# A change to a kernel

A Trainium2 kernel in raw Bass. Each change is traced through the code before it is run; then its result is given, and at the end why.

## The inputs

From the reference program:

~~~python
kernel_name = 'mk_adj_ffn_d1_adj_r2_02df37'
~~~

The reference program's inputs, by name, type and shape:

~~~text
x: float32 [128, 128, 256]
adj: float32 [128, 128, 128]
L0_gnn_Wv: float32 [256, 256]
L0_gnn_bv: float32 [256]
L0_gnn_aw: float32 [512, 1]
L0_gnn_ab: float32 [1]
L0_gnn_Wk: float32 [3, 256, 256]
L0_gnn_bk: float32 [3, 256]
L0_ffn_switch_w: float32 [16, 256]
L0_ffn_switch_b: float32 [16]
L0_ffn_expert_w: float32 [16, 256, 256]
L0_ffn_expert_b: float32 [16, 256]
~~~

## The kernel

This version passes the check below. Parts that the changes do not touch are left out, as marked.

~~~python
from contextlib import ExitStack
import concourse.bass as bass
from concourse import mybir
P = 128
ALU = mybir.AluOpType
ACT = mybir.ActivationFunctionType
F32 = mybir.dt.float32
F32R = mybir.dt.float32r
BF16 = mybir.dt.bfloat16
U32 = mybir.dt.uint32
I32 = mybir.dt.int32
AX_X = mybir.AxisListType.X
# ... lines 13 to 16 left out
BODY = 16
G = 4
FILL_AT = 1
NOWHERE = 1.0e6
LAG_X1 = 2
# ... lines 22 to 27 left out
FIRST_STEP = 4
LAG_TILE = 16
LOADED = 16
def graph_then_experts(nc, x, adj, WvT, bv, aw, ab, Wk, bk, swT, sb_, ewT, eb, out):
    B, N, D = x.shape
    KT = D // P
    E = swT.shape[1]
# ... lines 35 to 40 left out
    ROW = D + 4
    NMR, RSTD, PROB, TOKEN = D, D + 1, D + 2, D + 3
# ... lines 43 to 45 left out
    RB, RI, RY = 4, 8, 8
    EPP = 2
    NB = BODY // G
    NG = B // G
    WOVEN = B + 1 - FIRST_STEP * G - LAG_TILE
    STEPPED = (NG - FIRST_STEP) * G
    LASTS = 2 * E - 1
# ... lines 53 to 59 stand in the diff
        def psum(name):
            return ctx.enter_context(nc.psum_tensor(name, [P, 512], F32))
        def sem(name):
            return ctx.enter_context(nc.semaphore(name))
        ps_z0 = [psum("ps_z0a"), psum("ps_z0b")]
        ps_z12 = [psum("ps_z12a"), psum("ps_z12b")]
        ps_xt = psum("ps_xt")
        ps_t = psum("ps_t")
        ps_lg = [psum("ps_lga"), psum("ps_lgb")]
        ps_set = ps_lg[1]
        ps_log, ps_tile = ps_lg
        ps_bx = [*ps_z12, ps_tile]
        ps_by = ps_z0
        ident = sb("ident", [P, P])
# ... lines 74 to 80 stand in the diff
        lent = sb("lent", [P, RY, D])
        wvt = lent[:, 4:4 + KT, :]
        awt = sb("awt", [P, 2, KT])
        bvt = sb("bvt", [P, KT])
        bvb = lent[:, 6, :].rearrange("p (t m) -> p t m", t=KT)
        abt = sb("abt", [P, 1])
# ... lines 87 to 91 left out
        w12h = sb("w12h", [P, KT, 2 * D], F32R)
        w12l = sb("w12l", [P, KT, 2 * D], F32R)
        lent_w = sb("lent_w", [P, KT * W0C])
        w0r = lent_w[:].rearrange("p (t d) -> p t d", t=KT)
        w0h = sb("w0h", [P, KT, W0C], F32R)
        w0l = sb("w0l", [P, KT, W0C], F32R)
# ... lines 98 to 108 stand in the diff
        xin = sb("xin", [P, BODY, D])
        ain = sb("ain", [P, BODY, N])
        rows = sb("rows", [P, BODY, ROW])
        rin = sb("rin", [P, RI, ROW])
        od = sb("od", [P, 2 * G, D])
        st1 = sb("st1", [P, 2, 6])
# ... lines 115 to 120 left out
        xth = sb("xth", [P, RB, D], F32R)
        xtl = sb("xtl", [P, RB, D], F32R)
# ... lines 123 to 157 left out
        tab_row = sb("tab_row", [P, NT], U32)
        tab_exp = sb("tab_exp", [P, NT], U32)
# ... lines 160 to 181 left out
        d_w12 = sem("d_w12")
        d_w0 = sem("d_w0")
        d_bk = sem("d_bk")
        d_r = sem("d_r")
        s_w12l = sem("s_w12l")
        s_w0l = sem("s_w0l")
# ... lines 188 to 196 stand in the diff
        d_fill = sem("d_fill")
        d_scat = [sem(f"d_scat{q}") for q in range(NB)]
        d_out = [sem(f"d_out{q}") for q in range(2)]
        s_fill = sem("s_fill")
        s_passed = sem("s_passed")
        s_pc = sem("s_pc")
# ... lines 203 to 228 left out
        s_x1 = sem("s_x1")
# ... lines 230 to 248 left out
        s_odw = sem("s_odw")
# ... lines 250 to 253 left out
        s_tab = sem("s_tab")
        d_row = [sem(f"d_row{r}") for r in range(RI)]
# ... lines 256 to 259 left out
        b_y = sem("b_y")
# ... lines 261 to 272 left out
        def valid(it, rel):
            return not isinstance(it, int) or 0 <= it * BODY + rel < B
        def ge(eng, s, value):
            if not isinstance(value, int) or value > 0:
                eng.wait_ge(s, value)
        def alone(eng):
            eng.sem_inc(s_passed, 1)
# ... lines 280 to 285 left out
        def step_of(i):
            return min(i // G, STEPPED // G) + 1
# ... lines 288 to 290 left out
        IT, G30, G31 = PASSES - 1, BODY - 2 * G, BODY - G
        OUT_LEFT = B - LAG_OUT + 1
        fill = rin[:, RI - 1, :]
        ewh_f = ewh[:].rearrange("p e t f -> p (e t f)")
        ewl_f = ewl[:].rearrange("p e t f -> p (e t f)")
# ... lines 296 to 305 left out
        def _(sp):
# ... lines 307 to 309 left out
            def load(c, q):
                sp.dma_start(xin[:, q * G:(q + 1) * G, :], xd[c]).then_inc(d_x[q], 16)
                sp.dma_start(ain[:, q * G:(q + 1) * G, :], ad[c]).then_inc(d_a[q], 16)
            def load_expert(e):
                if e >= EPP:
                    sp.wait_ge(s_ewl, (e - EPP + 1) * KT)
                sp.dma_start(ewr[:, e % EPP], ewT[e].rearrange("(t p) f -> p t f", p=P)).then_inc(d_ew[e % EPP], 16)
            sp.dma_start(xin[:, 0:G, :], xd[0]).then_inc(d_x[0], 16)
            sp.dma_start(wvt, WvT.rearrange("(t p) d -> p t d", p=P)).then_inc(d_v, 16)
            sp.dma_start(awt[:], aw.rearrange("p (h t) -> p h t", h=2)).then_inc(d_v, 16)
            sp.dma_start(bvt[:], bv).then_inc(d_v, 16)
            sp.dma_start(abt[:], ab.rearrange("(a o) -> a o", a=1).to_broadcast([P, 1])).then_inc(d_v, 16)
            sp.dma_start(xin[:, G:2 * G, :], xd[1]).then_inc(d_x[1], 16)
            sp.dma_start(ain[:, 0:G, :], ad[0]).then_inc(d_a[0], 16)
            sp.dma_start(swb[:], sb_.rearrange("(a o) -> a o", a=1).to_broadcast([P, E])).then_inc(d_r, 16)
# ... lines 325 to 343 stand in the diff
                sp.dma_start(outd[c], od[:, par * G:(par + 1) * G, :]).then_inc(d_out[par], 16)
            def load_tile(i):
                if i >= RI:
                    sp.wait_ge(b_fin, i - RI + 1)
                first = sp.value_load(tab_row[0:1, i:i + 1], min_val=0, max_val=TOP)
                sp.dma_start(rin[:, i % RI, :], rowbuf[bass.ds(first, P, E), :]).then_inc(d_row[i % RI], 16)
            def load_step(c):
                sp.wait_ge(d_scat[c % NB], 16 * G * (c // NB + 1))
                if c == FIRST_STEP:
                    sp.wait_ge(d_fill, 16)
                if c >= FIRST_STEP:
                    sp.wait_ge(s_tab, c - FIRST_STEP + 1)
                    for i in range((c - FIRST_STEP) * G, (c - FIRST_STEP + 1) * G):
                        load_tile(i)
            for c in range(NG + 1):
# ... lines 359 to 362 left out
                if 2 * c + 3 < E:
                    load_expert(2 * c + 3)
                if c + NB < NG:
                    sp.wait_ge(s_x1, (c + 1) * G)
                    load(c + NB, c % NB)
# ... lines 368 to 374 stand in the diff
            load_step(NG - 1)
            store(NG - 1)
            sp.wait_ge(s_tab, NG - FIRST_STEP + 1)
            for i in range(STEPPED, NT):
                load_tile(i)
            for par in range(2):
                sp.wait_ge(d_out[par], 16 * (B // G // 2))
            for r in range(RY):
                sp.wait_ge(b_sc[r], 16 * len(range(r, NT, RY)))
        @block.gpsimd
        def _(pool):
            pool.memset(fill, 0.0).then_inc(s_pc, 1)
            pool.wait_ge(s_pc, 1)
            pool.memset(rin[:, RI - 1, TOKEN:ROW], NOWHERE).then_inc(s_fill, 1)
            pool.memset(onesf[:], 1.0).then_inc(s_pc, 1)
            pool.memset(steps_bf[:], float(E)).then_inc(s_pc, 1)
# ... lines 391 to 399 stand in the diff
                               base=0, channel_multiplier=-1).then_inc(s_pc, 1)
            pool.iota(rev[:], pattern=[[0, G], [-1, E]], base=E, channel_multiplier=0,
                      allow_small_or_imprecise_dtypes=True).then_inc(s_pc, 1)
            pool.iota(pos[:, 1, G * E:(G + 1) * E], pattern=[[1, E]], base=0, channel_multiplier=0,
                      allow_small_or_imprecise_dtypes=True).then_inc(s_pc, 1)
            pool.iota(rows[:, 0:G, TOKEN], pattern=[[P, G]], base=0, channel_multiplier=1,
                      allow_small_or_imprecise_dtypes=True).then_inc(s_tok, 1)
            def slot_fn(it, k):
                g = k + LEAD_X0
                if valid(it, g):
                    q = g // G % 2
                    if g % G == 0:
                        pool.wait_ge(s_ve1, bat(it, g) + 1)
                        pool.tensor_tensor(r1[:, q, :], ve1[:, q, :], mhalf[:], ALU.pow).then_inc(s_r1, 1)
                        pool.wait_ge(s_r1, bat(it, g) + 1)
                    ge(pool, s_x0t, it * BODY + g - 1)
# ... lines 416 to 424 stand in the diff
                g = k - LAG_X1 - G
                if g % G == 0 and valid(it, g):
                    row_factors(it, g)
                g = k - LAG_OUT
                if valid(it, g):
                    if it * BODY + g == 0:
                        pool.wait_ge(d_fill, 16)
                        alone(pool)
# ... lines 433 to 435 left out
            def row_factors(it, g):
                r = g % BODY
                pool.wait_ge(s_ve2, bat(it, g) + 1)
                pool.tensor_tensor(rows[:, r:r + G, RSTD], ve2[:, g // G % 2, :], mhalf[:],
                                   ALU.pow).then_inc(s_r2, 1)
            def tokens(it, g):
                r = g % BODY
                pool.wait_ge(s_slot, bat(it, g) + 1)
                if bat(it, g) > 0:
                    pool.wait_ge(s_tok, bat(it, g))
                    alone(pool)
                    rp = (r - G) % BODY
                    pool.tensor_scalar(rows[:, r:r + G, TOKEN], rows[:, rp:rp + G, TOKEN],
                                       float(G * P), None, ALU.add).then_inc(s_tok, 1)
                pool.wait_ge(s_tok, bat(it, g) + 1)
                alone(pool)
            def row_scatter(it, g):
                r = g % BODY
                i = g // G % 2 * G + g % G
                pool.indirect_dma_start(
# ... lines 456 to 461 stand in the diff
                    if i == 0:
                        for b in range(c):
                            pool.wait_ge(d_out[b % 2], 16 * (b // 2 + 1))
                    pool.wait_ge(d_out[c % 2], 16 * (c // 2 + 1))
                pool.wait_ge(b_fin, i + 1)
                pool.indirect_dma_start(
                    out=out.rearrange("g n d -> (g n) d"),
                    out_offset=bass.IndirectOffsetOnAxis(ap=tok[:, i % RY:i % RY + 1], axis=0),
# ... lines 470 to 482 left out
            pool.memset(start[:], 0.0).then_inc(s_tk, 1)
            pool.memset(kept[:], 0.0).then_inc(s_tk, 1)
            pool.memset(step_u[:], 0.0).then_inc(s_tk, 1)
            pool.wait_ge(s_tk, 9)
            pool.iota(step_u[:, :, E - 1], pattern=[[TILE_U, LASTS]], base=TILE_U, channel_multiplier=0,
# ... lines 488 to 495 stand in the diff
            row_scatter(IT, G30)
            row_factors(IT, G31)
            for g in range(G30 + 1, G31):
                row_scatter(IT, g)
            tokens(IT, G31)
            for g in range(G31, BODY):
                row_scatter(IT, g)
            for i in range(WOVEN - 1, NT):
                scatter(i)
        @block.scalar
        def _(act):
# ... lines 507 to 509 left out
            act.wait_ge(s_pc, 2)
            act.activation(e1[:, 0, 0:1], onesf[:, 0:1], ACT.Exp)
            act.dma_start(w0r[:, :, 0:D], Wk[0].rearrange("(t p) d -> p t d", p=P)).then_inc(d_w0, 16)
            def slot_fn(it, k):
                g = k + LEAD_XT
                gx = k - LAG_XFT
                if it == 0 and k == FILL_AT:
                    act.wait_ge(s_fill, 1)
                    act.dma_start(rowbuf[0:E * P].rearrange("(p o) r -> p o r", o=E),
                                  fill.rearrange("p (o r) -> p o r", o=1).to_broadcast([P, E, ROW])).then_inc(d_fill, 16)
                if valid(it, g):
                    act.wait_ge(s_x0t, it * BODY + g + 1)
                    act.copy(xth[:, g % 2, :], ps_xt[:, 0:D]).then_inc(s_x0h, 1)
# ... lines 523 to 538 left out
                if valid(it, g):
                    act.wait_ge(s_st, it * BODY + g + 1)
                    ge(act, s_em, it * BODY + g - 1)
                    act.activation(e1[:, g % 2, :], ps_t[:, 0:P], ACT.Exp, bias=svs[:, g % 2, 1:2])
                    act.activation(e2[:, g % 2, :], ps_t[:, 0:P], ACT.Exp, bias=svs[:, g % 2, 2:3],
# ... lines 544 to 546 left out
                g = k - LAG_X1 - G + 1
                if g % G == 0 and valid(it, g):
                    row_moments(it, g)
                g = k + LEAD_STATS - G
                if g % G == 0 and valid(it, g):
# ... lines 552 to 554 left out
                    act.add(ve1[:, q, :], mv1[:, q * G:(q + 1) * G, 1], EPS).then_inc(s_ve1, 1)
# ... lines 556 to 559 left out
                if m is not None:
                    act.wait_ge(d_ew[m // KT % EPP], 16 * (m // KT // EPP + 1))
                    act.copy(piece(ewh_f, m), staged(m)).then_inc(s_ewh, 1)
# ... lines 563 to 568 left out
            def default_rows(it, g):
                b2 = g // G % 2
                j = g % G
                if j == 0:
                    act.wait_ge(s_slot, bat(it, g) + 1)
                    ge(act, d_out[b2], 16 * (bat(it, g) // 2))
                act.activation(od[:, b2 * G + j, :], rows[:, g % BODY, 0:D], ACT.Identity,
                               bias=oc[:, b2, j:j + 1], scale=oa[:, b2, j:j + 1]).then_inc(s_odw, 1)
            def row_moments(it, g):
                q = g // G % 2
                act.wait_ge(s_mv2, it * BODY + g + G)
                act.mul(nm2[:, q, :], mv2[:, q * G:(q + 1) * G, 0], -1.0)
                act.add(ve2[:, q, :], mv2[:, q * G:(q + 1) * G, 1], EPS).then_inc(s_ve2, 1)
# ... lines 582 to 584 left out
            def norm(i):
                act.wait_ge(d_row[i % RI], 16 * (i // RI + 1))
                ge(act, b_xt, before_in(i) + 1)
                if i == WOVEN:
                    act.wait_ge(s_x0t, B)
                act.activation(x0[:, xr(i), :], rin[:, i % RI, 0:D], ACT.Identity, bias=rin[:, i % RI, NMR:NMR + 1],
                               scale=rin[:, i % RI, RSTD:RSTD + 1]).then_inc(b_xf, 1)
            def high(i):
                act.wait_ge(b_xt, i + 1)
                src = ps_tile if i < WOVEN else ps_bx[i % 3]
                act.copy(xth[:, xr(i), :], src[:, 0:D]).then_inc(b_hi, 1)
            def tile(i):
                if i + 1 < NT:
                    high(i + 1)
                if i + 2 < NT:
# ... lines 600 to 610 left out
            row_moments(IT, G31)
# ... lines 612 to 615 left out
            for i in range(WOVEN, NT):
# ... lines 617 to 621 left out
        def _(dve):
# ... lines 623 to 627 left out
            def remainders():
                for kt in range(KT):
                    dve.wait_ge(s_wh, kt + 1)
                    dve.tensor_tensor(w12l[:, kt, :], w12r[:, kt, :], w12h[:, kt, :].bitcast(F32),
                                      ALU.subtract).then_inc(s_w12l, 1)
            def attention_columns():
# ... lines 634 to 638 left out
                link(dve.tensor_scalar(w0r[:, :, D + 2], w0r[:, :, D + 1], SLOPE, None, ALU.mult))
                link(dve.tensor_copy(w0h[:], w0r))
                dve.tensor_tensor(w0l[:], w0r, w0h[:].bitcast(F32), ALU.subtract).then_inc(s_w0l, 1)
                link(dve.tensor_tensor(csum[:, 0:1], cjs[:, 0:1], cjs[:, 1:2], ALU.add))
                link(dve.tensor_tensor(cvec[:, 1:2], csum[:, 0:1], abt[:], ALU.add))
                link(dve.tensor_scalar(cvec[:, 2:3], cvec[:, 1:2], SLOPE, None, ALU.mult))
            def hop_biases():
                dve.wait_ge(d_bk, 16)
# ... lines 647 to 659 stand in the diff
                def step(lag):
                    c, rest = divmod(it * BODY + k - lag, G)
                    return c if rest == 0 and FIRST_STEP <= c < NG - 1 else None
                counts, chooses = step(LAG_ROUTE + 3), step(LAG_ROUTE + 4)
                names, advances = step(LAG_ROUTE + 5), step(LAG_ROUTE + 6)
                gr = k - LAG_ROUTE
                gp = gr - 1
                routes = gr % G == 0 and valid(it, gr)
                places = gp % G == 0 and valid(it, gp)
                gf = gp - 1
                completes = gf % G == 0 and valid(it, gf)
                g = k - LAG_X1
                if valid(it, g):
                    biased_sum(it, g)
# ... lines 674 to 682 stand in the diff
                    sum_probs(it, gp)
                if completes:
                    norm_field(it, gf)
                g = k + LEAD_XT
                if valid(it, g):
                    dve.wait_ge(s_x0h, n(g))
                    if valid(it, k - LAG_XFT):
                        dve.wait_ge(s_xfe, n(k - LAG_XFT))
                    dve.tensor_tensor(xtl[:, g % 2, :], ps_xt[:, 0:D], xth[:, g % 2, :].bitcast(F32),
                                      ALU.subtract).then_inc(s_x0l, 1)
# ... lines 693 to 699 left out
                    advanced(advances)
                if it * BODY + k == 2:
                    centred()
                if routes:
                    add_bias(it, gr)
                if places:
# ... lines 706 to 714 stand in the diff
                    whole_tiles(counts)
                g = k
                if valid(it, g):
                    dve.wait_ge(s_z0, n(g))
                    dve.tensor_tensor(svs[:, g % 2, :], ps_z0[g % 2][:, D:W0C], cvec[:], ALU.add).then_inc(s_sv, 1)
                if counts is not None:
                    running(counts)
                if chooses is not None:
                    tile_rows(chooses)
                if names is not None:
                    reached(names)
                if routes:
# ... lines 727 to 735 stand in the diff
                if counts is not None:
                    starts(counts)
                    passed(counts)
                if names is not None:
                    limits(names)
# ... lines 741 to 749 left out
                i = woven(it, k)
                if i is not None:
                    low(i)
                m = piece_at(it, k)
                if m is not None:
# ... lines 755 to 760 stand in the diff
                    first_candidate(it, gr)
                g = k
                c = g % 2
                if valid(it, g):
                    dve.wait_ge(s_e, n(g))
# ... lines 766 to 770 left out
                if valid(it, g):
                    dve.wait_ge(s_em, n(g))
                    if g % G == 0:
                        dve.wait_ge(d_a[g // G], 16 * it + 16)
                    dve.tensor_tensor_reduce(al[:, c, :], ain[:, g % BODY, :], em[:, c, :], 1.0, ROW_EPS,
# ... lines 776 to 781 stand in the diff
                if places:
                    own_rows(it, gp)
# ... lines 784 to 790 stand in the diff
                dve.bn_stats(st1[:, g % 2, :], xin[:, g % BODY, :]).then_inc(s_st1, 1)
            def input_moments(it, g):
                dve.wait_ge(s_st1, it * BODY + g + 1)
                alone(dve)
                dve.bn_aggr(mv1[:, g % (2 * G), :], st1[:, g % 2, :]).then_inc(s_mv1, 1)
# ... lines 796 to 812 stand in the diff
            def row_moments(it, g):
                dve.wait_ge(s_st2, it * BODY + g + 1)
                alone(dve)
                dve.bn_aggr(mv2[:, g % (2 * G), :], st2[:, g % 2, :]).then_inc(s_mv2, 1)
            NRO = 11
            def over_experts(v):
                return v.rearrange("p (g o) -> p g o", o=1).to_broadcast([P, G, E])
            def per_expert(v):
                return v.rearrange("p (g e) -> p g e", e=E)
            def centred():
                dve.wait_ge(s_sws, 1)
                dve.scalar_tensor_tensor(
                    swc[:], ps_log[:, 2 * G * E:2 * G * E + E].rearrange("p (o e) -> p o e", o=1)
                    .to_broadcast([P, KT, E]), -1.0 / D, sw[:], ALU.mult, ALU.add).then_inc(s_swc, 1)
            def scaled_logits(it, g):
# ... lines 828 to 831 left out
                dve.tensor_tensor(lg[:], per_expert(ps_log[:, g // G % 2 * G * E:(g // G % 2 + 1) * G * E]),
                                  over_experts(rows[:, r:r + G, RSTD]), ALU.mult).then_inc(s_lgr, 1)
            def add_bias(it, g):
# ... lines 835 to 838 left out
                dve.tensor_tensor(lg[:], lg[:], swb[:].rearrange("p (o e) -> p o e", o=1).to_broadcast([P, G, E]),
                                  ALU.add).then_inc(s_lgb, 1)
# ... lines 841 to 843 left out
            def differences(it, g):
                dve.wait_ge(s_ro, bat(it, g) * NRO + 1)
                dve.tensor_tensor(df[:], lg[:], over_experts(mx[:]), ALU.subtract).then_inc(s_df, 1)
            def candidates(it, g):
                dve.wait_ge(s_df, bat(it, g) + 1)
                dve.scalar_tensor_tensor(wr[:], df[:], 0.0, rev[:], ALU.is_equal, ALU.mult).then_inc(s_ro, 1)
# ... lines 850 to 855 left out
            def sum_probs(it, g):
                dve.wait_ge(s_ex, bat(it, g) + 1)
                dve.tensor_reduce(sx[:], ex[:], AX_X, ALU.add).then_inc(s_ro, 1)
            def probability(it, g):
                r = g % BODY
                dve.wait_ge(s_ro, bat(it, g) * NRO + 4)
                dve.reciprocal(rows[:, r:r + G, PROB], sx[:]).then_inc(s_ro, 1)
            def positions(it, g):
                b2 = g // G % 2
                dve.wait_ge(s_pre, bat(it, g) + 1)
                if not isinstance(it, int) or g + it * BODY > 0:
                    dve.wait_ge(s_pos, bat(it, g))
                dve.tensor_tensor(
                    per_expert(pos[:, b2, :]), per_expert(ps_t[:, 2 * P:2 * P + (G + 1) * E]),
                    pos[:, 1 - b2, G * E:(G + 1) * E].rearrange("p (o e) -> p o e", o=1)
                    .to_broadcast([P, G + 1, E]), ALU.add).then_inc(s_pos, 1)
            def own_positions(it, g):
# ... lines 873 to 875 left out
                dve.tensor_tensor(sel[:], oh[:, b2], per_expert(pos[:, b2, 0:G * E]), ALU.mult).then_inc(s_ro, 1)
            def own_rows(it, g):
                dve.wait_ge(s_ro, bat(it, g) * NRO + 6)
                dve.tensor_reduce(slot[:], sel[:], AX_X, ALU.add).then_inc(s_ro, 1)
            def fields(it, g):
                r = g % BODY
                return bat(it, g), g // G % 2, r, rows[:, r:r + G, :]
            def norm_field(it, g):
                b, b2, r, f = fields(it, g)
                dve.wait_ge(s_r2, b + 1)
                dve.tensor_tensor(f[:, :, NMR], nm2[:, b2, :], f[:, :, RSTD], ALU.mult).then_inc(s_ro, 1)
            def dropped(it, g):
                b, b2, r, f = fields(it, g)
                dve.wait_ge(s_ro, b * NRO + 7)
                dve.tensor_scalar(far[:], slot[:], float(E * CAP), NOWHERE, ALU.is_ge, ALU.mult).then_inc(s_ro, 1)
                dve.tensor_tensor(pr[:], f[:, :, PROB], f[:, :, RSTD], ALU.mult).then_inc(s_ro, 1)
            def default_factors(it, g):
                b, b2, r, f = fields(it, g)
                ge(dve, s_odw, it * BODY + g - G)
                dve.wait_ge(s_ro, b * NRO + 8)
                dve.tensor_tensor(oc[:, b2, :], f[:, :, PROB], f[:, :, NMR], ALU.mult).then_inc(s_ro, 1)
                dve.wait_ge(s_ro, b * NRO + 10)
                dve.tensor_scalar(oa[:, b2, :], pr[:], 1.0, None, ALU.add)
            def row_of_token(it, g):
                b, b2, r, f = fields(it, g)
                ge(dve, d_scat[(r // G - 2) % NB], it * 16 * G + 16 * G * ((g // G - 2) // NB + 1))
                dve.scalar_tensor_tensor(idx[:, b2 * G:(b2 + 1) * G], far[:], float(E * P), slot[:], ALU.add,
                                         ALU.add).then_inc(s_slot, 1)
            NPK = 12
            def by_tile(v, n):
                return v.rearrange("p (t o) -> p t o", o=1).to_broadcast([P, n, E])
            def by_expert(v, n):
                return v.rearrange("p (o e) -> p o e", o=1).to_broadcast([P, n, E])
# ... lines 909 to 912 left out
            def backlog(c):
# ... lines 914 to 918 left out
                dve.scalar_tensor_tensor(left[:], count_of(c), float(TOP), done[:], ALU.min,
                                         ALU.subtract).then_inc(s_pick, 1)
# ... lines 921 to 923 left out
            def running(c):
                after(c, 2)
                dve.tensor_tensor_scan(upto[:], ones_e[:], full[:], 0.0, ALU.mult, ALU.add).then_inc(s_pick, 1)
            def starts(c):
                after(c, 3)
                dve.tensor_tensor(start[:, 0:E], done[:], upto[:, 0:E], ALU.subtract).then_inc(s_pick, 1)
# ... lines 930 to 932 left out
            def rises(c):
                after(c, 4)
                dve.tensor_tensor(rise[:], start[:, 0:E], start[:, 1:1 + E], ALU.subtract).then_inc(s_pick, 1)
            def steps(c):
                after(c, 6)
                dve.tensor_tensor(pick[:, 0:G, :], step_u[:, 0:G, :], by_expert(rise[:], G),
                                  ALU.add).then_inc(s_pick, 1)
            def picked(c):
                after(c, 7)
                dve.tensor_tensor(pick[:, 0:G, :], pick[:, 0:G, :], past[:, 0:G, :], ALU.mult).then_inc(s_pick, 1)
            def tile_rows(c):
                after(c, 8)
                i = (c - FIRST_STEP) * G
                with nc.allow_low_precision(reason="whole numbers, summed in float32 and below 2**24"):
                    dve.tensor_reduce(tab_row[:, i:i + G], pick[:, 0:G, :], AX_X, ALU.add).then_inc(s_pick, 1)
            def tile_experts(c):
                after(c, 9)
                i = (c - FIRST_STEP) * G
                dve.tensor_scalar(tab_exp[:, i:i + G], tab_row[:, i:i + G], E - 1, None,
                                  ALU.bitwise_and).then_inc(s_tab, 1)
            def reached(c):
                dve.scalar_tensor_tensor(want[:], start[:, 0:E], float(G * TILE_U), done[:], ALU.add,
                                         ALU.max).then_inc(s_pick, 1)
            def limits(c):
                dve.tensor_tensor(have[:], full[:, 1:1 + E], done[:], ALU.add).then_inc(s_pick, 1)
# ... lines 958 to 974 left out
            def last_tiles(turn):
# ... lines 976 to 979 left out
                if turn == 0:
                    after(NG, 0)
                    link(1, dve.scalar_tensor_tensor(left[:], count, float(TOP), done[:], ALU.min, ALU.subtract))
                    link(2, dve.tensor_scalar(left[:], left[:], float(TILE_U - E), None, ALU.add))
                    link(3, dve.tensor_scalar(full[:, 1:1 + E], left[:], -TILE_U, None, ALU.bitwise_and))
                    link(4, dve.tensor_tensor_scan(upto[:], ones_e[:], full[:], 0.0, ALU.mult, ALU.add))
                if turn == 1:
                    link(5, dve.tensor_tensor(start[:, 0:E], done[:], upto[:, 0:E], ALU.subtract))
                    link(6, dve.tensor_tensor(rise[:], start[:, 0:E], start[:, 1:1 + E], ALU.subtract))
                    link(7, dve.tensor_tensor(past, by_expert(upto[:, 1:1 + E], LASTS), by_tile(nth[:], LASTS),
                                              ALU.is_gt))
                if turn == 2:
                    link(8, dve.tensor_tensor(pick, step_u[:], by_expert(rise[:], LASTS), ALU.add))
                    link(9, dve.tensor_tensor(pick, pick, past, ALU.mult))
                if turn == 3:
                    link(10, dve.tensor_reduce(base[:], pick, AX_X, ALU.add))
                    link(11, dve.tensor_tensor(kept[:, 0:E], count, most[:], ALU.min))
                    link(12, dve.tensor_tensor(fall[:], kept[:, 0:E], kept[:, 1:1 + E], ALU.subtract))
                if turn == 4:
                    link(13, dve.tensor_tensor(pick, past, by_expert(fall[:], LASTS), ALU.mult))
                    link(14, dve.tensor_reduce(stop[:], pick, AX_X, ALU.add))
                if turn == 5:
                    link(15, dve.tensor_tensor(tab_row[:, STEPPED:NT], base[:], stop[:], ALU.min))
                    link(16, dve.tensor_tensor(over[:], base[:], stop[:], ALU.subtract))
# ... lines 1004 to 1018 stand in the diff
                else:
                    dve.tensor_tensor(tok[:, c:c + 1], rin[:, r, TOKEN:ROW], mask[:, i - STEPPED:i - STEPPED + 1],
                                      ALU.max)
                dve.scalar_tensor_tensor(yo[:, c, :], src, rin[:, r, PROB:PROB + 1],
                                         rin[:, r, 0:D], ALU.mult, ALU.add).then_inc(b_fin, 1)
            def tile(i):
# ... lines 1025 to 1031 stand in the diff
            for t in range(KT):
                link(dve.tensor_scalar(bvb[:, t, :], onesf[:], bvt[:, t:t + 1], None, ALU.mult))
            remainders()
            for k in range(-LEAD_STATS + G + 1, 0):
                slot_fn(0, k)
            attention_columns()
# ... lines 1038 to 1042 left out
            hop_biases()
            phase_a(dve, slot_fn, 1, 1)
            c = NG - 2
            norm_field(IT, G30)
            dropped(IT, G30)
            default_factors(IT, G30)
# ... lines 1049 to 1055 stand in the diff
            backlog(c)
            whole_tiles(c)
            running(c)
            low(WOVEN)
            starts(c)
            passed(c)
# ... lines 1062 to 1088 left out
            for i in range(WOVEN + 2, NT):
# ... lines 1090 to 1093 left out
        def _(pe):
# ... lines 1095 to 1099 left out
            def product(psum_out, part, lhs_h, lhs_l, rhs_h, rhs_l, start=False, stop=False):
                return pe.matmul(psum_out, lhs_l if part == 2 else lhs_h, rhs_l if part == 1 else rhs_h,
                                 start=start, stop=stop, skip_group_check=True)
            PARTS = [(part, t) for part in range(3) for t in range(KT)]
            def slot_fn(it, k):
# ... lines 1105 to 1107 left out
                def times_w(psum_out, w_h, w_l, steps, stop):
                    for part, t in steps:
                        ts = slice(t * P, (t + 1) * P)
                        mm = product(psum_out, part, xth[:, c, ts], xtl[:, c, ts], w_h[:, t, :], w_l[:, t, :],
                                     start=(part == 0 and t == 0), stop=stop and (part, t) == PARTS[-1])
                    return mm
# ... lines 1114 to 1121 left out
                if valid(it, g):
                    pe.wait_ge(s_x0, n(g))
                    for t in range(KT):
                        mm = pe.transpose(ps_xt[:, t * P:(t + 1) * P], x0[:, g % 2, t * P:(t + 1) * P], ident[:])
                    mm.then_inc(s_x0t, 1)
                if valid(it, k):
# ... lines 1128 to 1132 left out
                    times_w(ps_z12[c][:], w12h, w12l, PARTS[:3], False)
# ... lines 1134 to 1141 left out
                if valid(it, k):
                    if valid(it, k - 2):
                        pe.wait_ge(s_hb, n(k - 2))
                    if it * BODY + k == 0:
                        pe.wait_ge(s_w0l, 1)
                    times_w(ps_z0[c][:, 0:W0C], w0h, w0l, PARTS, True).then_inc(s_z0, 1)
                if valid(it, g):
                    pe.wait_ge(s_tte, n(g))
                    pe.wait_ge(s_z2, n(g))
                    pe.matmul(ps_z12[d][:, D:2 * D], tt[:, d, :], z2[:, d, :], start=False, stop=True,
                              skip_group_check=True).then_inc(s_tz2, 1)
# ... lines 1153 to 1158 left out
                if valid(it, k):
                    if it * BODY + k == 0:
                        pe.wait_ge(s_w12l, KT)
                    times_w(ps_z12[c][:], w12h, w12l, PARTS[3:4], False)
                    pe.wait_ge(s_sv, n(k))
                    pe.transpose(ps_t[:, 0:P], svs[:, c, 0:1].to_broadcast([P, P]), ident[:]).then_inc(s_st, 1)
                    times_w(ps_z12[c][:], w12h, w12l, PARTS[4:], True).then_inc(s_z12, 1)
                if valid(it, gx):
                    logits(it, gx)
                if valid(it, g):
                    pe.wait_ge(s_z1, n(g))
                    pe.matmul(ps_z0[d][:, 0:D], tt[:, d, :], z1[:, d, :], start=False, stop=True,
                              skip_group_check=True).then_inc(s_tz1, 1)
                if it * BODY + k == 1:
                    pe.wait_ge(d_r, 32)
                    for t in range(KT):
                        mm = pe.matmul(ps_log[:, 2 * G * E:2 * G * E + E], onesf[:], sw[:, t, :],
                                       start=(t == 0), stop=(t == KT - 1))
                    mm.then_inc(s_sws, 1)
# ... lines 1178 to 1182 left out
            def turned_rows(it, g):
                ge(pe, s_xfe, it * BODY + g)
                pe.wait_ge(s_x1, it * BODY + g + 1)
                for t in range(KT):
                    mm = pe.transpose(ps_xt[:, D + t * P:D + (t + 1) * P], rows[:, g % BODY, t * P:(t + 1) * P],
                                      ident[:])
                mm.then_inc(s_xft, 1)
            def logits(it, g):
# ... lines 1191 to 1195 left out
                if j == 0:
                    ge(pe, s_lgr, bat(it, g))
                for t in range(KT):
                    mm = pe.matmul(ps_log[:, (b2 * G + j) * E:(b2 * G + j + 1) * E], xft[:, t * P:(t + 1) * P],
                                   swc[:, t, :], start=(t == 0), stop=(t == KT - 1), skip_group_check=True)
                if j == G - 1:
                    mm.then_inc(s_log, 1)
            def counts(it, g, alone_in_bank):
# ... lines 1204 to 1208 left out
                for sh in range(1, G + 1):
                    pe.matmul(ps_t[:, o + sh * E:o + (G + 1) * E], steps_bf[:], ohf[:, 0:(G + 1 - sh) * E],
                              start=(sh == 1), stop=False, skip_group_check=True)
                pe.matmul(ps_t[:, o:o + G * E], before_bf[:], ohf, start=False, stop=True,
                          skip_group_check=True).then_inc(s_pre, 1)
            def turn(i):
                if i < WOVEN:
                    ge(pe, b_fin, i)
# ... lines 1217 to 1224 left out
                for t in range(KT):
                    mm = pe.transpose(dst[:, t * P:(t + 1) * P], x0[:, xr(i), t * P:(t + 1) * P], ident[:])
                mm.then_inc(b_xt, 1)
            at = {}
            def experts_of(i, m):
                pe.wait_ge(s_tab, step_of(i))
                _, at_i = nc.values_load_multi_w_load_instructions(
                    tab_exp[0:1, i:i + m], [mybir.EngineType.PE], min_val=0, max_val=E - 1)
                for j in range(m):
# ... lines 1234 to 1240 stand in the diff
                if i >= WOVEN + 2:
                    pe.wait_ge(b_fin, i - 1)
                if i < WOVEN:
                    experts_of(i, 1)
                e = at.pop(i)
                pe.wait_ge(b_lo, i + 1)
                y = ps_tile[:, D:2 * D] if i < WOVEN else ps_by[i % 2][:, 0:D]
                c = xr(i)
# ... lines 1249 to 1258 stand in the diff
                    experts_of(i + 1, G)
                if i + 1 >= STEPPED and (i + 1 - STEPPED) % LOADED == 0:
                    experts_of(i + 1, min(LOADED, NT - i - 1))
                if i + 2 < NT:
                    turn(i + 2)
            slot_fn(0, -LEAD_XT)
            pe.wait_ge(s_vc, KT)
            for t in range(KT):
                mm = pe.matmul(ps_set[:, 2 * KT:2 * KT + 2], bvb[:, t, :], awt[:, :, t],
                               start=(t == 0), stop=(t == KT - 1))
            mm.then_inc(s_pe0, 1)
# ... lines 1270 to 1272 left out
            experts_of(WOVEN, G - WOVEN % G)
# ... lines 1274 to 1279 left out
            for i in range(WOVEN + 2, NT):
                tile(i)
def kernel(x, adj, L0_gnn_Wv, L0_gnn_bv, L0_gnn_aw, L0_gnn_ab, L0_gnn_Wk, L0_gnn_bk, L0_ffn_switch_w,
# ... lines 1283 to 1287 left out
    ins = {
# ... lines 1289 to 1291 left out
        "ewT": np.transpose(L0_ffn_expert_w, (0, 2, 1)), "eb": L0_ffn_expert_b,
# ... lines 1293 to 1295 left out
    for name, a in ins.items():
        a = np.ascontiguousarray(a)
        arrays[f"in_{name}"] = a
        args.append(nc.dram_tensor(f"in_{name}", a.shape, mybir.dt.from_np(a.dtype), kind="ExternalInput").ap())
    out = nc.dram_tensor("out_0", list(x.shape), mybir.dt.float32, kind="ExternalOutput").ap()
# ... lines 1301 to 1303 left out
~~~

## The check

Each version is built for the chip and then run in the instruction-level simulator with its race detector on. The run must end, and the outputs must be finite and agree with the reference within bounds. A version can fail by a data race, a semaphore race, a deadlock, NaN or inf, wrong values, a read of memory that it has not written, or a refusal by the build. The simulator fills memory that was never written with NaN and refuses most reads of bytes that still belong to an earlier tile.

## Change 1, to the kernel above

~~~diff
--- before.py
+++ after.py
@@ -53,7 +53,6 @@
     NT = STEPPED + LASTS
     assert N == P and Wk.shape[0] == 3 and B % BODY == 0 and G == 4
     rowbuf = nc.dram_tensor("rowbuf", [ROWS, ROW], F32, kind="Internal").ap()
-    parts = nc.dram_tensor("parts", [2, E, D], F32R, kind="Internal").ap()
     with ExitStack() as ctx:
         def sb(name, shape, dt=F32):
             return ctx.enter_context(nc.sbuf_tensor(name, shape, dt))
@@ -74,7 +73,6 @@
         onesf = sb("onesf", [P, P])
         steps_bf = sb("steps_bf", [P, P], BF16)
         before_bf = sb("before_bf", [P, P], BF16)
-        two_ones = sb("two_ones", [P, P], F32R)
         rev = sb("rev", [P, G, E])
         swb = sb("swb", [P, E])
         sw = sb("sw", [P, KT, E])
@@ -98,11 +96,10 @@
         lent_b = sb("lent_b", [P, 3 * D])
         bkr = lent_b[:].rearrange("p (k d) -> p k d", k=3)
         bias = sb("bias", [P, D])
+        below = sb("below", [P, D])
         hb = sb("hb", [P, 2, D])
-        ebr = sb("ebr", [E, D])
-        ebh = sb("ebh", [E, D], F32R)
-        ebl = sb("ebl", [E, D], F32R)
-        ebp = sb("ebp", [P, E * D], F32R)
+        xb = sb("xb", [P, 2, D])
+        ebf = sb("ebf", [P, E * D])
         ewr = sb("ewr", [P, EPP, KT, D])
         ewh = sb("ewh", [P, E, KT, D], F32R)
         ewl = sb("ewl", [P, E, KT, D], F32R)
@@ -188,9 +185,9 @@
         s_bias = sem("s_bias")
         s_hb = sem("s_hb")
         d_eb = sem("d_eb")
-        d_ebp = sem("d_ebp")
-        s_eb = sem("s_eb")
-        s_ebz = sem("s_ebz")
+        s_below = sem("s_below")
+        s_xb = sem("s_xb")
+        b_row = sem("b_row")
         d_ew = [sem(f"d_ew{q}") for q in range(EPP)]
         d_x = [sem(f"d_x{q}") for q in range(NB)]
         d_a = [sem(f"d_a{q}") for q in range(NB)]
@@ -325,19 +322,10 @@
             sp.dma_start(sw[:], swT.rearrange("(t p) e -> p t e", p=P)).then_inc(d_r, 16)
             sp.dma_start(ain[:, G:2 * G, :], ad[1]).then_inc(d_a[1], 16)
             sp.dma_start(bkr, bk.rearrange("(a k) d -> a k d", a=1).to_broadcast([P, 3, D])).then_inc(d_bk, 16)
-            sp.dma_start(ebr[:], eb).then_inc(d_eb, 16)
             load_expert(0)
             for q in range(2, NB):
                 load(q, q)
             load_expert(1)
-            def load_biases():
-                sp.wait_ge(s_eb, 2)
-                sp.dma_start(parts[0].bitcast(F32), ebh[:].bitcast(F32)).then_inc(d_ebp, 16)
-                sp.dma_start(parts[1].bitcast(F32), ebl[:].bitcast(F32)).then_inc(d_ebp, 16)
-                sp.wait_ge(d_ebp, 32)
-                sp.wait_ge(s_ebz, 2)
-                sp.dma_start(ebp[0:2, :].bitcast(F32),
-                             parts.rearrange("r e d -> r (e d)").bitcast(F32)).then_inc(d_ebp, 16)
             def store(c):
                 sp.wait_ge(s_odw, (c + 1) * G)
                 par = c % 2
@@ -368,7 +356,7 @@
                 if 2 * c + 4 < E:
                     load_expert(2 * c + 4)
                 if c == 1:
-                    load_biases()
+                    sp.dma_start(ebf[:], eb.rearrange("(a e) d -> a (e d)", a=1).to_broadcast([P, E * D])).then_inc(d_eb, 16)
                 if c >= 2:
                     store(c - 2)
             load_step(NG - 2)
@@ -391,9 +379,7 @@
             pool.memset(mhalf[:], -0.5).then_inc(s_pc, 1)
             pool.memset(cvec[:], 0.0).then_inc(s_pc, 1)
             pool.memset(w0r[:, :, D:W0C], 0.0).then_inc(s_pc, 1)
-            pool.memset(two_ones[:].bitcast(F32), 0.0).then_inc(s_pc, 1)
-            pool.wait_ge(s_pc, 7)
-            pool.memset(two_ones[0:2, :].bitcast(F32), 1.0).then_inc(s_pc, 1)
+            pool.wait_ge(s_pc, 6)
             pool.affine_select(ident[:], onesf[:], pattern=[[1, P]], compare_op=ALU.is_equal, fill=0.0,
                                base=0, channel_multiplier=-1).then_inc(s_pc, 1)
             pool.affine_select(before_bf[:], steps_bf[:], pattern=[[1, P]], compare_op=ALU.is_gt, fill=0.0,
@@ -416,9 +402,12 @@
                     alone(pool)
                     pool.tensor_scalar(x0[:, g % 2, :], xin[:, g % BODY, :], nm1[:, q, g % G:g % G + 1],
                                        r1[:, q, g % G:g % G + 1], ALU.add, ALU.mult).then_inc(s_x0, 1)
-                if it * BODY + k in (4, 5):
-                    half = (it * BODY + k - 4) * E * D // 2
-                    pool.memset(ebp[:, half:half + E * D // 2].bitcast(F32), 0.0).then_inc(s_ebz, 1)
+                g = k - LAG_X1
+                if valid(it, g):
+                    residual(it, g)
+                g = k - LAG_X1 + 1
+                if valid(it, g):
+                    biased_input(it, g)
                 i = woven(it, k - 1)
                 if i is not None:
                     scatter(i)
@@ -456,6 +445,21 @@
                     out=rowbuf, out_offset=bass.IndirectOffsetOnAxis(ap=idx[:, i:i + 1], axis=0),
                     in_=rows[:, r, :], in_offset=None, bounds_check=last_row, oob_is_err=False,
                 ).then_inc(d_scat[r // G], 16)
+            def biased_input(it, g):
+                if it * BODY + g == 0:
+                    pool.wait_ge(s_bias, 2)
+                ge(pool, s_x1, it * BODY + g - 1)
+                alone(pool)
+                pool.tensor_tensor(xb[:, g % 2, :], xin[:, g % BODY, :], bias[:], ALU.add).then_inc(s_xb, 1)
+            def residual(it, g):
+                r = g % BODY
+                if g % G == 0:
+                    ge(pool, d_scat[r // G], it * 16 * G + 16 * G * (g // BODY))
+                    ge(pool, s_odw, it * BODY + g - BODY + G)
+                pool.wait_ge(s_hb, it * BODY + g + 1)
+                pool.wait_ge(s_xb, it * BODY + g + 1)
+                alone(pool)
+                pool.tensor_tensor(rows[:, r, 0:D], hb[:, g % 2, :], xb[:, g % 2, :], ALU.add).then_inc(s_x1, 1)
             def scatter(i):
                 c = min(i // G + FIRST_STEP, NG - 1)
                 if i % G == 0 and i <= STEPPED - G:
@@ -488,8 +492,9 @@
                       allow_small_or_imprecise_dtypes=True).then_inc(s_tk, 1)
             last_row = pool.to_reg(ROWS - 1)
             top_row = pool.to_reg(TOK - 1)
-            pool.wait_ge(s_pc, 12)
+            pool.wait_ge(s_pc, 10)
             phase_a(pool, slot_fn, -LEAD_X0, 1)
+            residual(IT, BODY - 1)
             for g in range(OUT_LEFT - IT * BODY, G30):
                 row_scatter(IT, g)
             tokens(IT, G30)
@@ -647,13 +652,8 @@
                 dve.tensor_tensor(bias[:], bkr[:, 0, :], bkr[:, 1, :], ALU.add).then_inc(s_bias, 1)
                 dve.wait_ge(s_bias, 1)
                 dve.tensor_tensor(bias[:], bias[:], bkr[:, 2, :], ALU.add).then_inc(s_bias, 1)
-            def expert_biases(it, k):
-                if isinstance(it, int) and it == 0 and k == 0:
-                    dve.wait_ge(d_eb, 16)
-                    dve.tensor_copy(ebh[:], ebr[:]).then_inc(s_eb, 1)
-                if isinstance(it, int) and it == 0 and k == 1:
-                    dve.wait_ge(s_eb, 1)
-                    dve.tensor_tensor(ebl[:], ebr[:], ebh[:].bitcast(F32), ALU.subtract).then_inc(s_eb, 1)
+                dve.wait_ge(s_bias, 2)
+                dve.tensor_scalar(below[:], bias[:], -1.0, None, ALU.mult).then_inc(s_below, 1)
             def slot_fn(it, k):
                 def n(rel):
                     return it * BODY + rel + 1
@@ -674,9 +674,6 @@
                 i = woven(it, k - 1)
                 if i is not None:
                     finish(i)
-                g = k - LAG_X1
-                if valid(it, g):
-                    residual(it, g)
                 if routes:
                     scaled_logits(it, gr)
                 if places:
@@ -706,9 +703,6 @@
                     probability(it, gp)
                 if completes:
                     dropped(it, gf)
-                g = k - LAG_X1
-                if valid(it, g):
-                    row_stats(it, g)
                 if routes:
                     top_logit(it, gr)
                 if counts is not None:
@@ -727,9 +721,6 @@
                     differences(it, gr)
                 if completes:
                     default_factors(it, gf)
-                g = k - LAG_X1
-                if valid(it, g):
-                    row_moments(it, g)
                 g = k + LEAD_STATS - 1
                 if valid(it, g) and not G <= it * BODY + g < LEAD_STATS - 1:
                     input_moments(it, g)
@@ -755,6 +746,9 @@
                     dve.wait_ge(s_ewh, m + 1)
                     dve.tensor_tensor(piece(ewl_f, m), staged(m), piece(ewh_f, m).bitcast(F32),
                                       ALU.subtract).then_inc(s_ewl, 1)
+                g = k - LAG_X1
+                if valid(it, g):
+                    row_stats(it, g)
                 if counts is not None:
                     steps(counts)
                 if routes:
@@ -776,6 +770,9 @@
                                              ALU.mult, ALU.add, rs[:, c:c + 1]).then_inc(s_al, 1)
                 if places:
                     own_positions(it, gp)
+                g = k - LAG_X1
+                if valid(it, g):
+                    row_moments(it, g)
                 if valid(it, g):
                     dve.wait_ge(s_al, n(g))
                     dve.reciprocal(ri[:, c:c + 1], rs[:, c:c + 1]).then_inc(s_ri, 1)
@@ -784,7 +781,6 @@
                 if valid(it, g):
                     dve.wait_ge(s_ri, n(g))
                     dve.tensor_scalar(tm[:, c, :], al[:, c, :], ri[:, c:c + 1], None, ALU.mult).then_inc(s_tm, 1)
-                expert_biases(it, k)
             def input_stats(it, g):
                 if g % G == 0:
                     dve.wait_ge(d_x[g % BODY // G], 16 * it + 16 * (g // BODY) + 16)
@@ -796,17 +792,9 @@
             def biased_sum(it, g):
                 dve.wait_ge(s_tz1, it * BODY + g + 1)
                 if it * BODY + g == 0:
-                    dve.wait_ge(s_bias, 2)
+                    dve.wait_ge(s_below, 1)
                 ge(dve, s_x1, it * BODY + g - 1)
-                dve.tensor_tensor(hb[:, g % 2, :], ps_z0[g % 2][:, 0:D], bias[:], ALU.add).then_inc(s_hb, 1)
-            def residual(it, g):
-                r = g % BODY
-                if g % G == 0:
-                    ge(dve, d_scat[r // G], it * 16 * G + 16 * G * (g // BODY))
-                    ge(dve, s_odw, it * BODY + g - BODY + G)
-                dve.wait_ge(s_hb, it * BODY + g + 1)
-                dve.scalar_tensor_tensor(rows[:, r, 0:D], hb[:, g % 2, :], 0.0, xin[:, r, :], ALU.max,
-                                         ALU.add).then_inc(s_x1, 1)
+                dve.tensor_tensor(hb[:, g % 2, :], ps_z0[g % 2][:, 0:D], below[:], ALU.max).then_inc(s_hb, 1)
             def row_stats(it, g):
                 dve.wait_ge(s_x1, it * BODY + g + 1)
                 dve.bn_stats(st2[:, g % 2, :], rows[:, g % BODY, 0:D]).then_inc(s_st2, 1)
@@ -1004,15 +992,31 @@
                     link(17, dve.tensor_scalar(mask[:], over[:], p16[:, 0:1], float(TOK), ALU.subtract, ALU.mult))
                     dve.tensor_scalar(tab_exp[:, STEPPED:NT], tab_row[:, STEPPED:NT], E - 1, None,
                                       ALU.bitwise_and).then_inc(s_tab, 1)
+            at = {}
+            def experts_of(i):
+                if i == 0:
+                    dve.wait_ge(d_eb, 16)
+                if i < STEPPED and i % G == 0 or i >= STEPPED and (i - STEPPED) % LOADED == 0:
+                    dve.wait_ge(s_tab, step_of(i))
+                    m = G if i < STEPPED else min(LOADED, NT - i)
+                    _, at_i = nc.values_load_multi_w_load_instructions(
+                        tab_exp[0:1, i:i + m], [mybir.EngineType.DVE], min_val=0, max_val=E - 1)
+                    for j in range(m):
+                        at[i + j] = at_i[j]
             def low(i):
                 dve.wait_ge(b_hi, i + 1)
                 src = ps_tile if i < WOVEN else ps_bx[i % 3]
                 dve.tensor_tensor(xtl[:, xr(i), :], src[:, 0:D], xth[:, xr(i), :].bitcast(F32),
                                   ALU.subtract).then_inc(b_lo, 1)
+                experts_of(i)
+                own = rin[:, i % RI, :]
+                dve.scalar_tensor_tensor(own[:, 0:D], ebf[:, bass.ds(at.pop(i) * D, D)], own[:, PROB:PROB + 1],
+                                         own[:, 0:D], ALU.mult, ALU.add).then_inc(b_row, 1)
             def finish(i):
                 c, r = i % RY, i % RI
                 src = ps_tile[:, D:2 * D] if i < WOVEN else ps_by[i % 2][:, 0:D]
                 dve.wait_ge(b_y, i + 1)
+                dve.wait_ge(b_row, i + 1)
                 ge(dve, b_sc[c], 16 * (i // RY))
                 if i < STEPPED:
                     dve.tensor_copy(tok[:, c:c + 1], rin[:, r, TOKEN:ROW])
@@ -1025,7 +1029,7 @@
                 if i + 1 < NT:
                     low(i + 1)
                 finish(i)
-            dve.wait_ge(s_pc, 12)
+            dve.wait_ge(s_pc, 10)
             for k in range(-LEAD_STATS, -LEAD_STATS + G + 1):
                 slot_fn(0, k)
             dve.wait_ge(d_v, 16 * 4)
@@ -1049,7 +1053,6 @@
             row_of_token(IT, G30)
             advanced(c - 1)
             biased_sum(IT, BODY - 1)
-            residual(IT, BODY - 1)
             row_stats(IT, BODY - 1)
             row_moments(IT, BODY - 1)
             finish(WOVEN - 1)
@@ -1234,7 +1237,6 @@
                     at[i + j] = at_i[j]
             def expert(i):
                 if i == 0:
-                    pe.wait_ge(d_ebp, 48)
                     pe.wait_ge(s_ewl, E * KT)
                 if i == WOVEN:
                     pe.wait_ge(s_hb, B)
@@ -1249,10 +1251,9 @@
                 for part, t in PARTS:
                     ts = slice(t * P, (t + 1) * P)
                     w = bass.ds(e * EW + t * D, D)
-                    product(y, part, xth[:, c, ts], xtl[:, c, ts], ewh_f[:, w], ewl_f[:, w],
-                            start=(part == 0 and t == 0))
-                pe.matmul(y, two_ones[:], ebp[:, bass.ds(e * D, D)], start=False, stop=True,
-                          skip_group_check=True).then_inc(b_y, 1)
+                    mm = product(y, part, xth[:, c, ts], xtl[:, c, ts], ewh_f[:, w], ewl_f[:, w],
+                                 start=(part == 0 and t == 0), stop=(part, t) == PARTS[-1])
+                mm.then_inc(b_y, 1)
             def tile(i):
                 expert(i)
                 if i + 1 < STEPPED and (i + 1) % G == 0:
~~~

### Trace

1. Diff, hunk by hunk.
 - DRAM `parts` and the SBUF tensors `two_ones`, `ebr`, `ebh`, `ebl`, `ebp` go; `below`, `xb`, `ebf` come.
 - Semaphores `d_ebp`, `s_eb`, `s_ebz` become `s_below`, `s_xb`, `b_row`.
 - SP: `load_biases` becomes one broadcast DMA into `ebf`, counted on `d_eb`.
 - Pool: two memsets of `two_ones` and two of `ebp` go; `s_pc` thresholds go 7 to 6 and 12 to 10; `residual` and `biased_input` arrive in `slot_fn`, with one tail `residual`.
 - DVE: `below` is computed; `expert_biases` and `residual` leave; `row_stats` and `row_moments` move later in the slot; `biased_sum` becomes a max against `below`; `low` loads expert numbers and adds the bias to `rin`; `finish` waits on `b_row`.
 - PE: the `d_ebp` wait and the bias matmul go; the last product now carries `stop`.

2. Space. Removed are 3 x D x 4 bytes (`ebr`, `ebh`, `ebl`) and 512 bytes; added are D x 4 and 2D x 4. `ebf` has `ebp`'s size. The total shrinks by 512 bytes, and the semaphore count is unchanged.

3. Does the algebra hold? max(z, -bias) + (x + bias) equals max(z + bias, 0) + x. For experts, y*p + (row + eb*p) equals (y + eb)*p + row. Both agree.

4. `s_pc`: one memset of `two_ones` stood before the old wait of 7, so 6 is right; two increments left in all, so 12 becomes 10 on Pool and on DVE.

5. Pool operands: `residual` adds `hb` and `xb`, and `biased_input` adds `xin` and `bias`, all in SBUF, so the ban on PSUM for GpSimd is respected. `biased_sum` on DVE has one PSUM input and `below` in SBUF, which is legal.

6. Are `hb` and `xb` overwritten early? `biased_sum` for g waits `ge(dve, s_x1, it * BODY + g - 1)`, so residual g-2 has finished; `biased_input` has the same wait on Pool. At Pool slot 2, `residual(0)` needs `s_xb` 1, which slot 1 supplied. At the tail, slot k = BODY handles `biased_input(BODY-1)`, then the explicit `residual(IT, BODY - 1)` follows. The `s_xb` wait also orders the two Pool instructions.

7. Can `bias` or `below` be read early? Pool waits `s_bias` 2 at g = 0, DVE waits `s_below` 1. Both are raised in `hop_biases`, ahead of DVE's `phase_a(dve, slot_fn, 1, 1)`.

8. Does `rows` lose protection? `residual` on Pool keeps the `d_scat` and `s_odw` waits. SP's refill of `xin` waits `s_x1`, now raised by the Pool add, which itself waited on `s_xb`, hence on the read of `xin`.

9. `low`: `rin` is changed after `b_hi` i+1, which follows `b_xt` i+1, hence the transpose of the row normalised by `norm(i)`. The wait between turn and norm is on a left-out line. `finish` waits `b_row` i+1. `d_eb` is awaited at i = 0. The `s_tab` wait is on DVE's own increments, but `b_hi` already presupposes SP's `load_tile`, which sits behind the same `s_tab` step.

10. Moved blocks reuse the Python name `g`. Where `row_stats` is inserted, `g = k - LAG_X1` is followed by routes code on `gr`, and then by `g = k` and `c = g % 2`. That place is harmless. On Pool, the next use is `g = k - LAG_X1 - G`, also reset.

11. Where `row_moments` is inserted, the question is the same. Before the hunk, `g = k` governed the reduce (`s_al`), then `own_positions`, then `if valid(it, g): dve.wait_ge(s_al, n(g))` and the reciprocal. Now `g = k - LAG_X1` stands between, and no line sets `g` back. After the reciprocal come only `if places: own_rows(it, gp)` and then `if valid(it, g): dve.wait_ge(s_ri, n(g))` with the `tm` multiply. So both the reciprocal and the multiply run under g = k - 2, while `c` stays k % 2.

12. First trips, pass 0.
 - k = 0: the reduce fills `al[0]`, `s_al` = 1; then g = -2, `valid` gives 0 <= -2 false, so no reciprocal and no `tm`. `s_ri` = `s_tm` = 0.
 - k = 1: the reduce raises `s_al` to 2; g = -1, skipped again. `s_tm` = 0.
 - k = 2: the slot opens with `biased_sum(0, 0)`, whose first line is `dve.wait_ge(s_tz1, it * BODY + g + 1)`, that is `s_tz1` >= 1. The first `tm` multiply stands near the end of this same slot.

13. Who raises `s_tz1`? PE's `pe.matmul(ps_z0[d][:, 0:D], tt[:, d, :], z1[:, d, :], ...)`, after `pe.wait_ge(s_z1, n(g))`, with `s_tte` awaited above it. `tt` is the turned form of `tm`, signalled by `s_tm`; the turning instruction and its wait on `s_tm` are on left-out lines. With token 0's `tm` never produced in slot 0 or 1, PE cannot reach `s_tz1` 1 while `s_tm` is 0. DVE is an in-order queue and cannot reach the `tm` of slot 2 past its blocked wait. The cycle is DVE `s_tz1` -> PE -> `s_tm` -> DVE.

14. Had the chain run on, in slot 2 the reciprocal would wait `s_al` >= 1 although token 2's reduce raises it to 3. `rs` would then be read unordered behind its own writer; the Trainium skill's VectorE page says the DRAIN does not make a same-engine read-after-write safe. A race would come there, and wrong labelling of tokens, but those instructions lie behind the blocked wait.

15. Other removals: the PE waits on `d_ebp` went with the read of `ebp`; the last product's `stop` replaces the bias matmul's. Nothing else is found there.

16. Weighing: the stale `g` is certain on every schedule. Its first consequence is two missing `s_tm` counts and a DVE stop at slot 2; the race in `rs` and wrong values rank behind it. One unseen link is the `s_tm` wait on the consumer of `tm`. The forecast is a hang.

Verdict before the run: it deadlocks (chance of passing: 3 in 100).

### Result

The version deadlocked.

~~~text
DeadlockException: Deadlock detected!
simulate(): machine quiescent with 32 timeline(s) still parked — deadlock:
  core 0 I-16335: parked on SemWait { wait: SyncWait { sync_type: semaphore, id: 153, ant_name: Some("s_tm"), wait_mode: sem_ge_imm, wait_value: Some(1), wait_reg: None }, receive_overhead_ns: 29 }
  core 0 I-2505: parked on SemWait { wait: SyncWait { sync_type: semaphore, id: 138, ant_name: Some("s_ve1"), wait_mode: sem_ge_imm, wait_value: Some(2), wait_reg: None }, receive_overhead_ns: 35 }
  core 0 I-4647: parked on SemWait { wait: SyncWait { sync_type: semaphore, id: 154, ant_name: Some("s_tt"), wait_mode: sem_ge_imm, wait_value: Some(1), wait_reg: None }, receive_overhead_ns: 8 }
[cut]
~~~

## Trying a fix

Steps 11 to 13 found this: the moved `row_moments` block leaves `g` stale. The parked `s_tm` wait for 1 is the count that step 12 shows missing; its owner is likely PE. `s_ve1` for 2 matches Pool, held downstream. The message is cut, so DVE's wait is unseen.

~~~diff
--- before.py
+++ after.py
@@ -774,4 +774,5 @@
                 if valid(it, g):
                     row_moments(it, g)
+                g = k
                 if valid(it, g):
                     dve.wait_ge(s_al, n(g))
~~~

With `g = k` restored, slot 0 waits `s_al` 1, which its reduce raised, and produces the first `s_tm`; `tm` and the reciprocal again match `c`. The line adds no instruction, count or space. The other moved block, `row_stats`, is followed by its own reset. What could still show are faults hidden behind slot 2: Pool's new `residual`, or the bias added in `rin` by `low`. Their printed waits close, so a pass is likely. Chance of passing: 83 in 100.

The patched version passed the check.

The run confirms that `g = k` ends the hang, with no race or wrong value reported; the patched version was not run on a chip. The patch cures the fault and gives up no part of the change. The try's sentence that the line adds no instruction or count holds only against the kernel before the change: against the version that hung, slots 0 and 1 again emit the reciprocal, the `tm` multiply, their waits and their counts. That PE owns the parked `s_tm` wait, and that Pool is held downstream, remain inferences over left-out lines. No second place needs mending: `row_stats` is followed by its own `g = k`.

## Why change 1 failed

The deciding rule comes from the code: a wait needs an increment that does not sit behind it. Before the change, `row_moments` stood ahead of `g = k + LEAD_STATS - 1`, and the `g = k` set before the reduce still held at the reciprocal and the `tm` multiply. The skill page on hangs lists an unsatisfiable set of semaphore waits as a cause, so a chip would hang too (not run).

The trace in hindsight. The trace's forecast was right, and by the real cause. Step 11 decided it, finding the unreset `g`; steps 12 and 13 carried it to a missing `s_tm` count.

The place of DVE's stop is less sure. Token 0's `tm` must be turned before PE passes the `s_tte` wait that follows slot 1's `ps_z0` products. If PE makes that turn, its `s_tm` wait stands before the second `s_z0` count, and DVE stops no later than slot 1's `dve.wait_ge(s_z0, n(g))`, ahead of that slot's reduce (inferred, since the turn is on left-out lines). Step 12's `s_al` of 2, and the stop at slot 2 in steps 12, 13 and 16, would then come too late.

The first result settles step 13's open link: something does wait for `s_tm` at 1. The stop at `s_tz1` is not shown in the printed lines. Step 6's slot k = BODY rests on the left-out `phase_a`, and step 9 names a left-out wait.

Step 14's second fault, the reciprocal waiting for 1 after the reduce made 3, was never reached. The patched version does not have it: with g = k, n(g) is 3 there.

To carry over. When a block that assigns a shared name such as `g` is moved inside a long function, list every later read of that name up to the next assignment, and evaluate the guards, wait counts and operands there, with the first and last trips included.
